# A change to a kernel

A Trainium2 kernel in raw Bass. Each change is traced through the code before it is run; then its result is given, and at the end why.

## The inputs

From the reference program:

~~~python
kernel_name = 'mk_flamingo_gated_d2_seqx_r8_9b3e4b'
~~~

The reference program's inputs, by name, type and shape:

~~~text
x: float32 [16, 128, 256]
ctx_2048: float32 [16, 128, 256]
mask_BxS2_if1: int32 [16, 128]
g_xattn: float32 [2]
g_ffn: float32 [2]
L0_xattn_ln_w: float32 [256]
L0_xattn_ln_b: float32 [256]
L0_xattn_wq: float32 [2048, 256]
L0_xattn_wq_scale: float32 []
L0_xattn_q_in_scale: float32 [256]
L0_xattn_wqx: float32 [2048, 256]
L0_xattn_wqx_scale: float32 []
L0_xattn_qx_in_scale: float32 [256]
L0_xattn_wk: float32 [1024, 256]
L0_xattn_wk_scale: float32 []
L0_xattn_k_in_scale: float32 [256]
L0_xattn_wv: float32 [1024, 256]
L0_xattn_wv_scale: float32 []
L0_xattn_v_in_scale: float32 [256]
L0_xattn_w_kv_x: float32 [2048, 256]
L0_xattn_qln_w: float32 [128]
L0_xattn_qln_b: float32 [128]
L0_xattn_kln_w: float32 [128]
L0_xattn_kln_b: float32 [128]
L0_xattn_qxln_w: float32 [128]
L0_xattn_qxln_b: float32 [128]
L0_xattn_kxln_w: float32 [128]
L0_xattn_kxln_b: float32 [128]
L0_xattn_wproj: float32 [256, 4096]
L0_xattn_proj_w_scale: float32 []
L0_xattn_proj_in_scale: float32 []
L0_xattn_proj_smooth: float32 [4096]
L0_ffn_gate_w: float32 [704, 256]
L0_ffn_up_w: float32 [704, 256]
L0_ffn_down_w: float32 [256, 704]
L0_ffn_gate_s: float32 [704]
L0_ffn_up_s: float32 [704]
L0_ffn_down_s: float32 [256]
L1_xattn_w_q: float32 [256, 256]
L1_xattn_w_k: float32 [64, 256]
L1_xattn_w_v: float32 [64, 256]
L1_xattn_w_o: float32 [256, 256]
L1_xattn_b_o: float32 [256]
L1_ffn_w_gate: float32 [256, 8]
L1_ffn_w1: float32 [8, 256, 1024]
L1_ffn_w2: float32 [8, 1024, 256]
~~~

## The kernel

This version passes the check below. Parts that the changes do not touch are left out, as marked.

~~~python
from contextlib import ExitStack
import numpy as np
import concourse.bass as bass
from concourse import mybir
F32 = mybir.dt.float32
FR = mybir.dt.float32r
BF16 = mybir.dt.bfloat16
I32 = mybir.dt.int32
U32 = mybir.dt.uint32
U16 = mybir.dt.uint16
ALU = mybir.AluOpType
ACT = mybir.ActivationFunctionType
AX = mybir.AxisListType.X
NB = 16
S = 128
H = 256
NT = NB * S
EPS = 1e-5
G = 8
N = G * NB
# ... lines 21 to 25 left out
E = 8
# ... lines 27 to 29 left out
GELU = ACT.Gelu_apprx_tanh
# ... lines 31 to 36 left out
    at, n = {}, 0
    for name in SMALL:
        at[name] = n
# ... lines 40 to 43 left out
        self.sem, self.n = sem, 0
    def up(self):
        self.n += 1
        return self.sem, 1
    def at(self):
        return self.sem, self.n
def build(nc, x, xctxT, maskT, maskrow, small, wqT, wqxT, wkT, wvT, wkvT, smooth, wprojT, gateT, upT, downT, downs,
# ... lines 51 to 53 left out
    with ctx:
        def sem(name):
            return ctx.enter_context(nc.semaphore("s_" + name))
        def psum(name, shape, dt=F32):
            return ctx.enter_context(nc.psum_tensor(name, shape, dt))
        def sbt(stack):
            def sb(name, shape, dt=F32):
                return stack.enter_context(nc.sbuf_tensor(name, shape, dt))
# ... lines 62 to 64 left out
        PA = psum("PA", [128, 1024])
        B1 = psum("B1", [128, 512])
        B2 = psum("B2", [128, 512])
        SS = psum("SS", [128, 512])
        PO = psum("PO", [128, 2, 512])
        PC = psum("PC", [128, 512])
        PT = PC[:, 256:512].bitcast(BF16)
        POa, POb = PO[:, 0, :], PO[:, 1, :]
        PAh = [PA[:, 0:512], PA[:, 512:1024]]
        sb = sbt(ctx)
        X = sb("X", [128, NB, H])
        sm = sb("sm", [128, NSMALL])
        identf = sb("identf", [128, 128])
        identb = sb("identb", [128, 128], BF16)
        negib = sb("negib", [128, 128], BF16)
        with nc.sbuf_tensor("XQ", [128, 2, 2, NT], FR) as XQ:
# ... lines 81 to 83 left out
        st = sb("st", [128, NB, 6])
        mv = sb("mv", [128, NB, 2])
        rt = sb("rt", [128, 3, NB])
        th = sb("th", [128, 4])
        cx = sb("cx", [128, 1])
        half = sb("half", [128, 12])
# ... lines 90 to 97 left out
        acs, vs, ps = Steps(s_act), Steps(s_dve), Steps(s_pool)
# ... lines 99 to 105 left out
        def root_input(v, bs):
            r = slice(bs[0], bs[-1] + 1)
            moments(v, xr, bs)
            v.tensor_scalar(rt[:, 0, r], mv[:, r, 1], EPS, None, ALU.add).then_inc(s_lguess, 1)
# ... lines 110 to 113 left out
        def scaled(v, src, dst, bs, signal=None):
# ... lines 115 to 122 left out
        s_lguess, s_lroot = sem("lguess"), sem("lroot")
        s_lnorm = sem("lnorm")
        att0 = ExitStack()
        sb = sbt(att0)
        XB = sb("XB", [128, 2, 2, NT], BF16)
# ... lines 128 to 135 left out
        sb = sbt(early)
# ... lines 137 to 139 left out
        sb = sbt(att0)
# ... lines 141 to 185 left out
        s_S, s_mx, s_ST, s_ex, s_LO, s_y0, s_ys, s_rb, s_T2, s_rt, s_C, s_add = (
# ... lines 187 to 319 left out
        def pe_trans(pe, i, turned):
# ... lines 321 to 323 left out
            for h in range(6):
                if h == 4:
                    pe.wait_ge(s_mulk, i + 1)
                dst = B1[:, 128 * h:128 * h + 128] if h < 4 else B2[:, 128 * (5 - h):128 * (5 - h) + 128]
# ... lines 328 to 331 left out
        def pe_scores(pe, i):
# ... lines 333 to 340 left out
            t.then_inc(s_S, 1)
        def pe_shifted(pe, i):
            q, k, m = QT[i % 2], KT[i % 2], mx[i % 2]
# ... lines 344 to 353 stand in the diff
            pe.wait_ge(s_vq, i + 1)
            if i == N - 1:
                pe.wait_ge(s_ex, N)
            if i:
                pe.wait_ge(s_y0, i)
# ... lines 359 to 361 left out
            t.then_inc(s_LO, 1)
        def pe_turn(pe, i):
            pe.wait_ge(s_rb, i + 1)
            if i:
                pe.wait_ge(s_add, i)
# ... lines 367 to 369 left out
        def pe_outproj(pe, i):
            g = i // NB
            pe.wait_ge(s_rt, i + 1)
# ... lines 373 to 686 left out
        def pool_quad_round(p, q4, n):
# ... lines 688 to 690 left out
            dst = XQ[:, k, c, ts] if k < 2 else XB[:, k - 2, c, ts]
# ... lines 692 to 758 left out
        def pool_attention_0(p):
            p.memset(identf[:], 0.0).then_inc(*ps.up())
            p.wait_ge(*ps.at())
            p.affine_select(out=identf[:], in_=identf[:], compare_op=ALU.not_equal, fill=1.0, base=0, pattern=[[-1, 128]],
                            channel_multiplier=1).then_inc(s_ident, 1)
# ... lines 764 to 809 left out
        sb = sbt(ctx)
        LG = sb("LG", [128, NB, E])
        tri = sb("tri", [128, 128], BF16)
        onesb = sb("onesb", [128, 128], BF16)
        order = sb("order", [128, E])
        pcol = sb("pcol", [128, 1])
        bcol = sb("bcol", [128, NB])
        spare = sb("spare", [128, E, 2])
        zrow = nc.dram_tensor("zrow", [NT, 2 * H], F32, kind="Internal").ap()
        kv_stack = ExitStack()
        sb = sbt(kv_stack)
        K6 = sb("K6", [128, G, NT], BF16)
        VS = sb("VS", [128, NB, G, 9])
        ones1 = sb("ones1", [128, 128], BF16)
        MS = sb("MS", [128, NB, 128], BF16)
# ... lines 825 to 832 left out
        sb = sbt(ffn0)
# ... lines 834 to 840 left out
        for q4 in range(4):
# ... lines 842 to 857 left out
        bank = {0: (SS, POa), 1: (POb, PC)}
        s_f, s_gh, s_gl0, s_gl1, s_fd, s_dw = (sem(n) for n in ("f", "gh", "gl0", "gl1", "fd", "dw"))
        s_xh, s_xld, s_xlp = (sem(n) for n in ("xh", "xld", "xlp"))
        s_gate, s_up, s_silu, s_hd, s_down, s_fx = (sem(n) for n in ("gate", "up", "silu", "hd", "down", "fx"))
# ... lines 862 to 866 left out
        s_qtt, s_qxt, s_qp, s_qpa, s_qr, s_ql = (sem(n) for n in ("qtt", "qxt", "qp", "qpa", "qr", "ql"))
        s_qst = [sem(f"qst{i}") for i in range(4)]
# ... lines 869 to 925 left out
        def pe_down(pe, b):
            q4, j = divmod(b, 4)
            ps_ = (B1, B2)[b % 2]
# ... lines 929 to 931 left out
            if j == 0:
                pe.wait_ge(s_hd, NI * q4 + NI)
            if b >= 2:
                pe.wait_ge(s_fx, b - 1)
# ... lines 936 to 939 left out
            t.then_inc(s_down, 1)
# ... lines 941 to 956 left out
        def pe_last_turn(pe):
            pe.wait_ge(s_xf, 6)
            pe.wait_ge(s_lnorm, layer_norm_count(1, 3))
            for c, ps_ in ((0, B1), (1, B2)):
                for j in range(4):
# ... lines 962 to 970 stand in the diff
                pe.wait_ge(s_kr, 4)
                pe.wait_ge(s_kvr, 4)
            elif q4 == 1:
                pe.wait_ge(s_qr, 2)
            elif q4 == 2:
# ... lines 976 to 982 stand in the diff
                t.then_inc(s_qtt, 1)
# ... lines 984 to 994 stand in the diff
                    t = pe.matmul(ps_, WQ[:, c, 128 * ti:128 * ti + 128], XF[:, c, 512 * q4:512 * q4 + 512], start=c == 0,
                                  stop=c == 1)
                t.then_inc(s_qp, 1)
        def pe_feed_forward_0(pe):
            pe.wait_ge(s_add, N)
# ... lines 1000 to 1013 left out
        def act_parts(a, q4):
# ... lines 1015 to 1020 left out
            a.activation(XH[q4][:], XF[:, :, q], ACT.Copy).then_inc(s_xh, 1)
        def act_gate_up_parts(a):
# ... lines 1023 to 1025 left out
            for n in range(2):
                a.activation(GH[:, n], GR[:, n], ACT.Copy).then_inc(s_gh, 1)
# ... lines 1028 to 1058 left out
        def act_query_proj(a, q4, tis=(0, 1)):
            qs = QS2[q4 % 2]
            if q4 == 0 and 0 in tis:
                a.wait_ge(s_kv, 4)
                a.wait_ge(s_ks, 64)
            if q4 >= 2 and 0 in tis:
                a.wait_ge(s_qst[q4 - 2], 32)
            for ti in tis:
                a.wait_ge(s_qp, 2 * q4 + ti + 1)
                a.activation(qs[:, ti, 0, :], proj_banks(q4)[ti], ACT.Copy).then_inc(s_qpa, 1)
                a.wait_ge(s_qr, 2 * q4 + ti + 1)
                a.activation(qs[:, ti, 1, :], RQ[ti], ACT.Copy).then_inc(s_qpa, 1)
# ... lines 1071 to 1121 left out
        def dve_masks(v):
            v.wait_ge(*vs.at())
            v.wait_ge(s_caus, 1)
            v.tensor_tensor(MS[:], mrf.rearrange("p (b m) -> p b m", m=128),
                            caus[:].unsqueeze(1).broadcast_to([128, NB, 128]), ALU.add).then_inc(*vs.up())
# ... lines 1127 to 1132 left out
        def dve_layer_scale(v, layer, q4):
            v.wait_ge(s_lroot, layer_root_count(layer, q4))
            scaled(v, xr, z_of, range(4 * q4, 4 * q4 + 4), s_lnorm)
        def dve_down(v, b):
            v.wait_ge(s_down, b + 1)
            v.tensor_tensor(X[:, b, :], (B1, B2)[b % 2][:, 0:H], X[:, b, :], ALU.add).then_inc(s_fx, 1)
            if b % 4 == 3:
                v.wait_ge(s_fx, b + 1)
        def dve_query_proj(v, q4, tis=(0, 1)):
            qs = QS2[q4 % 2]
            for ti in tis:
                v.wait_ge(s_qpa, 4 * q4 + 2 * ti + 1)
                v.tensor_tensor(RQ[ti], proj_banks(q4)[ti], qs[:, ti, 0, :], ALU.subtract).then_inc(s_qr, 1)
                v.wait_ge(s_qpa, 4 * q4 + 2 * ti + 2)
                v.tensor_tensor(qs[:, ti, 2, :], RQ[ti], qs[:, ti, 1, :], ALU.subtract).then_inc(s_ql, 1)
        def dve_feed_forward_0(v):
# ... lines 1149 to 1151 left out
            for q4 in range(4):
                for n in range(NI):
# ... lines 1154 to 1161 left out
                        dve_masks(v)
                    if q4 == 0 and n == 0:
# ... lines 1164 to 1169 stand in the diff
                        dve_query_proj(v, q4 - 2)
                if q4 in (1, 2):
# ... lines 1172 to 1174 left out
        def pool_query_stores(p, q4):
            for ti in range(2):
                p.wait_ge(s_ql, 2 * q4 + ti + 1)
                p.dma_start(qsc[:, 128 * ti:128 * ti + 128, 512 * q4:512 * q4 + 512].rearrange("a f t -> f a t"),
                            QS2[q4 % 2][:, ti]).then_inc(s_qst[q4], 16)
# ... lines 1180 to 1185 left out
        def pool_feed_forward_0(p):
            p.wait_ge(s_LO, N)
# ... lines 1188 to 1194 left out
            p.memset(caus[:], 0.0).then_inc(*ps.up())
            p.wait_ge(*ps.at())
# ... lines 1197 to 1202 stand in the diff
            pool_query_stores(p, 1)
            pool_layer_root(p, 2, 2)
            pool_layer_root(p, 2, 3)
            pool_query_stores(p, 2)
        ffn0.close()
# ... lines 1208 to 1230 stand in the diff
        s_wog = sem("wog")
        s_qg = [sem(f"qg{i}") for i in range(4)]
        s_sel, s_ot1, s_oe = (sem(n) for n in ("sel", "ot1", "oe"))
        s_vpz, s_vp, s_xb = (sem(n) for n in ("vpz", "vp", "xb"))
# ... lines 1235 to 1246 stand in the diff
            i = (n - first) // k
            return i if n >= first and (n - first) % k == 0 and i < limit else None
        def heads_at(i):
            b, d = divmod(i, 4)
            return b, 2 * d, slice(128 * b, 128 * b + 128)
        def of_block(b):
            return b // 4, slice(128 * (b % 4), 128 * (b % 4) + 128)
        def of_slots(p1):
            return p1[:].rearrange("p (h x n) -> p x h n", h=2, n=128)
        def sp_next_rows(sp, k):
            sp.wait_ge(s_lnorm, next_count(next_bs[k][-1]))
            for b in next_bs[k]:
                sp.dma_start(zrow[128 * b:128 * b + 128, 0:H], z_of(b)).then_inc(s_zr, 16)
            bs = slice(next_bs[k][0], next_bs[k][-1] + 1)
            sp.dma_start(zrow.rearrange("(b p) h -> p b h", p=128)[:, bs, H:2 * H], X[:, bs, :]).then_inc(s_zr, 16)
            sp.dma_start(out.rearrange("b p h -> p b h")[:, bs, :], X[:, bs, :]).then_inc(s_out, 16)
        def sp_maxima(sp, b):
            sp.wait_ge(s_mte, b + 1)
            for half in range(2):
                sp.dma_start(Q6[64 * half + 48:64 * half + 49, of_block(b)[0], :, of_block(b)[1]],
                             MT[b % 2][16 * half:16 * half + 16, :]).then_inc(s_mr[b % 2], 16)
        def sp_queries(sp, q4, half):
            if half == 0:
                sp.wait_ge(s_qst[q4], 32)
            for z in range(NP):
                r0 = 64 * half + 8 * z
                src = qsc[QPART[z]].rearrange("(a h d) t -> h d a t", h=2, d=8)[half]
                sp.dma_start(Q6[r0:r0 + 8, q4, :, :], src[:, :, 512 * q4:512 * q4 + 512]).then_inc(
                    s_qg[q4], 16)
        def sp_attention_1(sp):
            sp.wait_ge(s_hd, 12)
            for half in range(2):
                sp_queries(sp, 0, half)
            sp.wait_ge(s_hd, 24)
            for half in range(2):
                sp_queries(sp, 1, half)
            for n in range(LAST):
                b = every(n, 4, 5, NB)
                if b is not None:
# ... lines 1286 to 1298 stand in the diff
        def pe_raw(pe, i):
            b, g0, tok_ = heads_at(i)
            if i == 0:
# ... lines 1302 to 1339 stand in the diff
                    r = slice(64 * half, 64 * half + 8 * NP + 1)
                    o = 512 * half + 256 * g2
                    t = pe.matmul(STB[:, o:o + 256], K6[r, g, tok_], Q6[r, of_block(b)[0], 2 * g:2 * g + 2, of_block(b)[1]], start=True, stop=True)
# ... lines 1343 to 1369 stand in the diff
                t = pe.transpose(TR[u % 2][:, o:o + 128], OTS[u % 2][:, 128 * j:128 * j + 128], identf[:])
# ... lines 1371 to 1377 stand in the diff
        def pe_out_proj(pe, b):
            pe.wait_ge(s_oe, b + 1)
# ... lines 1380 to 1383 left out
            for c in range(2):
                t = pe.matmul(PC[:, 0:H], AOT[:, c, :], WO[:, c, :], start=c == 0, stop=c == 1)
            t.then_inc(s_C, 1)
# ... lines 1387 to 1395 stand in the diff
                pe.wait_ge(s_lg, b - 3)
            for c in range(2):
                t = pe.transpose(next_bank(b)[:, 128 * c:128 * c + 128], z_of(b)[:, 128 * c:128 * c + 128], identf[:])
# ... lines 1399 to 1451 stand in the diff
            pe_out_turn(pe, 15)
            pe_out_proj(pe, 15)
            for b in (12, 13, 14):
                pe_next_turn(pe, b)
            for b in (12, 13, 14):
                pe_logits(pe, b)
            pe_next_turn(pe, 15)
            pe_logits(pe, 15)
        def act_max_turned(a, b):
# ... lines 1461 to 1480 stand in the diff
                a.wait_ge(s_C, N + b)
            a.activation(AOT[:].rearrange("p c n -> p (c n)"), SS[:, 0:256], ACT.Copy).then_inc(s_oe, 1)
        def act_next_turn(a, b):
            a.wait_ge(s_nt, b + 1)
            a.activation(XF[:, :, 128 * b:128 * b + 128], next_bank(b)[:, 0:256].rearrange("p (c n) -> p c n", c=2),
                         ACT.Copy).then_inc(s_xt, 1)
# ... lines 1487 to 1515 stand in the diff
            act_split_w1(a, 0, 0)
            act_next_turn(a, 15)
        def dve_maximum_1(v, i):
            b, d = divmod(i, 4)
# ... lines 1520 to 1533 stand in the diff
                v.wait_ge(s_ot1, b - 1)
            o = AO[b % 2][:, 128 * hb:128 * hb + 128].rearrange("p (y h d) -> p h y d", y=8, h=2)
            v.tensor_tensor(o, t4[:, :, :, 0:8], rl[:].unsqueeze(3).broadcast_to([128, 2, 8, 8]), ALU.mult).then_inc(s_y0, 1)
        def dve_residual_1(v, b):
            v.wait_ge(s_C, N + b + 1)
            v.wait_ge(s_xb, b + 1)
            v.scalar_tensor_tensor(out=X[:, b, :], in0=PC[:, 0:H], scalar=th[:, 1:2], in1=X[:, b, :], op0=ALU.mult,
                                   op1=ALU.add).then_inc(s_add, 1)
# ... lines 1542 to 1550 stand in the diff
                t = v.scalar_tensor_tensor(out=z_of(b), in0=X[:, b, :], scalar=mv[:, b, 0:1],
                                           in1=rt[:, 1, b:b + 1].broadcast_to([128, H]), op0=ALU.subtract, op1=ALU.mult)
# ... lines 1553 to 1565 stand in the diff
        def dve_attention_1(v):
            for i in range(8):
# ... lines 1568 to 1583 stand in the diff
                if b is not None:
                    dve_logits(v, b)
                if n in (73, 74):
                    dve_logits(v, n - 65)
# ... lines 1588 to 1615 stand in the diff
            dve_compare(v, range(4, 12))
            for b in range(NB - 4, NB):
                dve_logits(v, b)
        def pool_values(p, b):
# ... lines 1620 to 1622 left out
            if b >= 2:
                p.wait_ge(s_LO, N + 4 * b - 4)
            p.tensor_copy(V1[b % 2][:, :, 0:9], VS[:, b]).then_inc(s_vp, 1)
        def pool_bias(p, b):
            if b == 0:
                p.wait_ge(s_mask, 1)
            p.tensor_tensor(X[:, b, :], X[:, b, :], BO[:], ALU.add).then_inc(s_xb, 1)
        def pool_select(p, i):
            p.wait_ge(s_ex, N + i + 1)
            p1 = P1[i % 4][:].rearrange("p (h n) -> p h n", n=128)
            p.affine_select(out=p1, in_=p1, compare_op=ALU.is_ge, fill=0.0, base=0, pattern=[[0, 8], [1, 128]],
                            channel_multiplier=-1).then_inc(s_sel, 1)
        def pool_next_root(p, k):
            root_power(p, layer_root_count(3, k), next_bs[k])
        def pool_routing_constants(p):
            p.memset(trif, 1.0).then_inc(*ps.up())
# ... lines 1639 to 1654 stand in the diff
                b = every(n, 4, 7, NB)
                if b:
                    pool_values(p, b)
                b = every(n, 4, 8, NB)
# ... lines 1659 to 1668 left out
        sb = sbt(moe)
# ... lines 1670 to 1676 left out
        W8 = sb("W8", [128, E, 2])
# ... lines 1678 to 1691 left out
        HF = [sb(f"HF{i}", [128, 2, CAP]) for i in range(2)]
        HH, HL = (sb(f"HT{n}", [128, 8, CAP], FR) for n in "HL")
        EO = [sb(f"EO{i}", [128, 2, H]) for i in range(2)]
        W1H, W1L = ([sb(f"W1{n}0", [128, 2, FF], FR), w] for n, w in (("H", W1H1), ("L", W1L1)))
# ... lines 1696 to 1705 stand in the diff
        s_d = [sem(f"d{i}") for i in range(3)]
        s_st = [sem("st0"), sem("st1")]
# ... lines 1708 to 1714 left out
        def after_attention_1(e):
            e.wait_ge(s_lg, NB)
            e.wait_ge(s_xt, NB)
        def sp_load_w(sp, x_):
            i = x_ % 2
            if x_ == 0:
                sp.wait_ge(s_ST, N + N1)
# ... lines 1722 to 1726 left out
        def sp_experts(sp):
# ... lines 1728 to 1731 left out
            sp.wait_ge(s_st[1], 32 * E // 2)
            sp.wait_ge(s_out, 16 * len(next_bs))
# ... lines 1734 to 1740 stand in the diff
            else:
                pe.matmul(locs[:, 0:E * n], tri[:], OHB[:, blocks(0)], start=True, stop=False)
            for d in range(1, n):
                t = pe.matmul(locs[:, E * (b0 + d):E * (b0 + n)], onesb[:], R[:, b0:b0 + n - d, 2, :], start=False, stop=d == n - 1)
            if k == 0:
                for b in SETS[0]:
                    t = pe.matmul(locs[:, E * n:128], onesb[:], be(R[:, b, 2, :], NB - n), start=b == 0, stop=False)
            t.then_inc(s_who, 1)
# ... lines 1749 to 1755 stand in the diff
                for z in range(2):
                    t = pe.matmul(who[z], A[:, b, 128 * z:128 * z + 128], R[:, b].rearrange("p k e -> p (k e)"), start=b == 0,
# ... lines 1758 to 1768 left out
        def pe_tokens_turn(pe, x_):
# ... lines 1770 to 1773 left out
            for c in range(2):
                for s2 in range(2):
                    t = pe.transpose(POa[:, 256 * c + 128 * s2:256 * c + 128 * s2 + 128], D[x_ % 3][:, s2, 128 * c:128 * c + 128],
                                     identf[:])
# ... lines 1778 to 1784 stand in the diff
            if n >= 2:
                pe.wait_ge(s_silu, F24 + n - 1)
# ... lines 1787 to 1793 left out
        def pe_output(pe, x_):
            i = x_ % 2
            if x_:
                pe.wait_ge(s_fx, F16 + 2 * x_)
            else:
# ... lines 1799 to 1805 stand in the diff
                    for k, (a, b) in enumerate(((HH, W2H), (HL, W2H), (HH, W2L))):
                        t = pe.matmul(ps_[:, 0:H], a[:, ff, 128 * s2:128 * s2 + 128], b[i][:, ff, :], start=ff == 0 and k == 0,
                                      stop=ff == 7 and k == 2)
                t.then_inc(s_down, 1)
# ... lines 1810 to 1821 left out
        def act_split_w1(a, x_, z):
# ... lines 1823 to 1827 left out
            a.activation(W1H[i][:].rearrange("p c n -> p (c n)")[:, s_], W1[i][:].rearrange("p c n -> p (c n)")[:, s_],
                         ACT.Copy).then_inc(s_wh, 1)
        def act_split_w2(a, x_):
            i = x_ % 2
            for z in range(2):
                s_ = slice(1024 * z, 1024 * z + 1024)
                if x_ >= 2 and z == 0:
                    a.wait_ge(s_down, F16 + 2 * x_ - 2)
                a.activation(W2H[i][:].rearrange("p c n -> p (c n)")[:, s_], W2[i][:].rearrange("p c n -> p (c n)")[:, s_],
                             ACT.Copy).then_inc(s_wh, 1)
        def act_tokens(a, x_):
# ... lines 1839 to 1841 left out
            a.activation(DH[x_ % 2][:].rearrange("p c s -> p (c s)"), POa, ACT.Copy).then_inc(s_xt, 1)
        def act_gelu(a, x_, f2):
            n = 4 * x_ + f2
            hf = HF[n % 2][:].rearrange("p f s -> p (f s)")
# ... lines 1846 to 1852 stand in the diff
            a.activation(HH[:, 2 * f2:2 * f2 + 2, :].rearrange("p f s -> p (f s)"), hf, ACT.Copy).then_inc(s_hi, 1)
# ... lines 1854 to 1868 left out
        def dve_weights(v):
            v.wait_ge(s_exp, 1)
            v.tensor_reduce(SUM, L2[:], AX, ALU.add).then_inc(*vs.up())
# ... lines 1872 to 1921 left out
        def dve_routing(v):
# ... lines 1923 to 1926 left out
            for z in range(2):
# ... lines 1928 to 1930 left out
                v.scalar_tensor_tensor(out=TI[:, :, z], in0=w[:, 0:E], scalar=128.0, in1=TU[:, :, z], op0=ALU.mult,
                                       op1=ALU.add).then_inc(*vs.up())
# ... lines 1933 to 1935 left out
            for z in range(2):
                v.tensor_tensor(TU[:, :, z], who[z][:, 2 * E:3 * E], spare[:, :, z], ALU.mult).then_inc(*vs.up())
            v.tensor_tensor(TI[:], TI[:], spare[:], ALU.add).then_inc(*vs.up())
# ... lines 1939 to 1950 left out
        def dve_tokens(v, x_):
            i = x_ % 2
            v.wait_ge(s_xt, F16 + x_ + 1)
# ... lines 1954 to 1957 left out
        def dve_hidden_lower(v, x_, f2):
# ... lines 1959 to 1961 left out
            if x_ and f2 == 0:
                v.wait_ge(s_down, F16 + 2 * x_)
            v.tensor_tensor(hl, HF[n % 2][:].rearrange("p f s -> p (f s)"), hh, ALU.subtract).then_inc(s_hd, 1)
        def dve_output(v, x_):
            i = x_ % 2
            if x_ >= 2:
# ... lines 1968 to 1974 stand in the diff
            dve_routing(v)
# ... lines 1976 to 1985 left out
        def pool_slots(p):
            p.wait_ge(s_ST, N + N1)
            p.iota(si[:], pattern=[[1, CAP]], base=0, channel_multiplier=0).then_inc(*ps.up())
            p.wait_ge(*ps.at())
            p.tensor_copy(slots[:], si[:]).then_inc(s_slots, 1)
        def pool_gather(p, x_):
            i = x_ % 3
            if x_ == 0:
                p.wait_ge(s_idx, 1)
                p.wait_ge(s_zr, 16 * (NB + len(next_bs)))
            if x_ >= 3:
                p.wait_ge(s_nt, F16 + x_ - 2)
                p.wait_ge(s_fx, F16 + 2 * (x_ - 3) + 2)
# ... lines 1999 to 2001 left out
        def pool_split_w(p, x_):
            i = x_ % 2
            if x_ >= 2:
                p.wait_ge(s_down, F16 + 2 * x_ - 2)
# ... lines 2006 to 2109 left out
~~~

## The check

Each version is built for the chip and then run in the instruction-level simulator with its race detector on. The run must end, and the outputs must be finite and agree with the reference within bounds. A version can fail by a data race, a semaphore race, a deadlock, NaN or inf, wrong values, a read of memory that it has not written, or a refusal by the build. The simulator fills memory that was never written with NaN and refuses most reads of bytes that still belong to an earlier tile. The race detector takes semaphore waits and drains, with what follows from them, as order. Queue order serves between TensorE's matmuls and transposes, except in the row-tile case below; on another engine it does not order a compute instruction's write after an earlier compute instruction's read, whatever the distance. It also counts as data races, when nothing orders them, two engines on one PSUM bank and 32-partition quadrant, reads included; two matmuls from different row tiles of one tiling mode into one bank and quadrant; and two Pool instructions in which different Q7 cores both read or both write the same 16 partitions, the cores being counted from each operand's start partition. A wait on an engine's compute instruction covers its earlier compute instructions. Most reads of SBUF or PSUM bytes last written under another tensor's name are refused, padding included.

## Change 1, to the kernel above

~~~diff
--- before.py
+++ after.py
@@ -344,10 +344,10 @@
             pe.wait_ge(s_mx, i + 1)
             for z in range(2):
                 pe.matmul(SS[:, 256 * z:256 * z + 256], k[:, 128 * z:128 * z + 128], q[:, 256 * z:256 * z + 256],
-                          start=True, stop=False)
-                for h in (2 * z, 2 * z + 1):
-                    t = pe.matmul(SS[:, 128 * h:128 * h + 128], m[:, h:h + 1].broadcast_to([128, 128]), negib[:],
-                                  start=False, stop=h % 2 == 1)
+                          start=z == 0, stop=False)
+            for h in range(4):
+                t = pe.matmul(SS[:, 128 * h:128 * h + 128], m[:, h:h + 1].broadcast_to([128, 128]), negib[:],
+                              start=False, stop=h == 3)
             t.then_inc(s_ST, 1)
         def pe_weigh(pe, i):
             p, v = PP[i % 2], (V[i % 7], VR1[i % 4])
@@ -962,9 +962,9 @@
                     t = pe.transpose(ps_[:, 128 * j:128 * j + 128], z_of(12 + j)[:, 128 * c:128 * c + 128], identf[:])
                 t.then_inc(s_tz, 1)
         def turn_banks(q4):
-            return (SS[:], PC[:]) if q4 == 2 else (B1[:], B2[:]) if q4 == 3 else PAh
+            return (SS[:], PC[:]) if q4 >= 2 else PAh
         def proj_banks(q4):
-            return (POa, POb) if q4 == 2 else (SS[:], PC[:]) if q4 == 3 else PAh
+            return (SS[:], PC[:]) if q4 >= 2 else PAh
         def pe_query_turn(pe, q4):
             pe.wait_ge(s_lnorm, layer_norm_count(2, q4))
             if q4 == 0:
@@ -976,7 +976,7 @@
                 pe.wait_ge(s_mte, 1)
                 pe.wait_ge(s_hd, 24)
             else:
-                pe.wait_ge(s_fx, 16)
+                pe.wait_ge(s_qr, 6)
             for c, ps_ in enumerate(turn_banks(q4)):
                 for j in range(4):
                     t = pe.transpose(ps_[:, 128 * j:128 * j + 128], z_of(4 * q4 + j)[:, 128 * c:128 * c + 128], identf[:])
@@ -984,11 +984,6 @@
         def pe_query_proj(pe, q4):
             if q4 == 0:
                 pe.wait_ge(s_wq, 16)
-            if q4 == 2:
-                pe.wait_ge(s_silu, 24)
-                pe.wait_ge(s_hd, 24)
-            if q4 == 3:
-                pe.wait_ge(s_mte, 2)
             pe.wait_ge(s_qxt, 2 * q4 + 2)
             for ti, ps_ in enumerate(proj_banks(q4)):
                 for c in range(2):
@@ -1164,6 +1159,8 @@
                         dve_layer_root(v, 3)
                     if q4 == 0 and n == 1:
                         dve_layer_scale(v, 1, 3)
+                    if q4 == 1 and n == 2:
+                        dve_routing_constants(v)
                     if q4 > 1 and n == 1:
                         dve_layer_scale(v, 2, q4 - 2)
                     if q4 > 1 and n == 5:
@@ -1197,6 +1194,7 @@
             p.affine_select(out=caus[:], in_=caus[:], compare_op=ALU.is_ge, fill=NEG, base=0, pattern=[[-1, 128]],
                             channel_multiplier=1).then_inc(s_caus, 1)
             pool_parts(p, 3)
+            pool_routing_constants(p)
             pool_layer_root(p, 2, 0)
             pool_query_stores(p, 0)
             pool_layer_root(p, 2, 1)
@@ -1208,23 +1206,22 @@
         att1 = ExitStack()
         sb = sbt(att1)
         WO = sb("WO", [128, 2, H])
+        fill0 = sb("fill0", [128, 4096])
         V1 = [sb(f"V1{i}", [128, G, 32]) for i in range(2)]
-        fill2 = sb("fill2", [128, 1024])
+        OTS = [sb(f"OTS{i}", [128, 512]) for i in range(2)]
         AO = [sb(f"AO{i}", [128, H]) for i in range(2)]
         AOT = sb("AOT", [128, 2, 128])
         rl = sb("rl", [128, 2, 8])
         WG = sb("WG", [128, 2, E])
-        fill0 = sb("fill0", [128, 736])
-        OTS = [sb(f"OTS{i}", [128, 512]) for i in range(2)]
-        fill3 = sb("fill3", [128, 3072])
+        fill1 = sb("fill1", [128, 736])
         P1 = [sb(f"P1{i}", [128, 1024]) for i in range(4)]
-        fill1 = sb("fill1", [128, 768])
+        fill2 = sb("fill2", [128, 768])
         Q6 = sb("Q6", [128, 4, 16, 512], BF16)
         mxb = [sb(f"mxb{i}", [128, 32], BF16) for i in range(2)]
         MT = [sb(f"MT{i}", [32, 128], BF16) for i in range(2)]
-        ti = sb("ti", [128, 128], I32)
-        trif = ti[:].bitcast(F32)
-        OT = [B1, B2]
+        ti = sb("ti", [128, 192], I32)
+        trif = ti[:, 0:128].bitcast(F32)
+        OT = B1
         TR = [SS, PC]
         STB = PO[:].rearrange("p a n -> p (a n)")
         N1 = NB * 4
@@ -1235,12 +1232,18 @@
         s_mt, s_mte = sem("mt"), sem("mte")
         s_mr = [sem("mr0"), sem("mr1")]
         s_nt, s_xt, s_lgp, s_lg, s_zr = (sem(n) for n in ("nt", "xt", "lgp", "lg", "zr"))
-        s_rcp, s_rcd, s_out = sem("rcp"), sem("rcd"), sem("out")
+        s_rcp, s_out = sem("rcp"), sem("out")
         next_bs = [range(0, 4), range(4, 8), range(8, 12), range(12, 15), range(15, 16)]
         NEXT = {32: 0, 48: 1, 64: 2}
         LAST = N1 + 11
         def next_count(b):
-            return 8 + (b // 4 + 1 if b < 8 else b - 5 if b < 12 else 7 + (b == 15))
+            return 8 + (b + 1 if b < 12 else 13 + (b == 15))
+        def raw_bank(i, half):
+            return PAh[half] if i < 8 else (B2[:], PAh[0], PAh[1])[(2 * (i - 8) + half) % 3]
+        def maxima_read(i, half):
+            return N + 2 * i + half + 1
+        def maxima_bank(b):
+            return OT if b else SS
         def next_bank(b):
             return PC if b < 8 else (PAh[0], PAh[1], POa, POb)[b % 4]
         def every(n, k, first, limit):
@@ -1286,13 +1289,12 @@
                     sp_maxima(sp, b)
                     if 2 <= b < 6:
                         sp_queries(sp, 1 + b // 2, b % 2)
-                if n == 14:
-                    sp.wait_ge(s_down, 16)
-                    sp.wait_ge(s_qst[3], 32)
+                if n == 12:
+                    sp.wait_ge(s_qp, 8)
                     sp.dma_start(WO[:], w1o.rearrange("(c p) n -> p c n", p=128)).then_inc(s_wog, 16)
                     sp.dma_start(WG[:], wgate.rearrange("(c p) n -> p c n", p=128)).then_inc(s_wog, 16)
-                if n - 2 in NEXT and n < 64:
-                    sp_next_rows(sp, NEXT[n - 2])
+                if n - 7 in NEXT and n < 64:
+                    sp_next_rows(sp, NEXT[n - 7])
             sp_load_w(sp, 0)
             for k in range(2, 5):
                 sp_next_rows(sp, k)
@@ -1302,38 +1304,38 @@
                 pe.wait_ge(s_qr, 4)
                 pe.wait_ge(s_mask, 1)
                 pe.wait_ge(s_kg, 16 * 2 * (NP + 1))
-            else:
-                pe.wait_ge(s_mx, N + i)
+            elif i < 8:
+                pe.wait_ge(s_mx, maxima_read(i - 1, 1))
+            if i == 8:
+                pe.wait_ge(s_fx, 16)
             if i % 16 == 0:
                 pe.wait_ge(s_qg[b // 4], 16 * 2 * NP)
             for half in range(2):
-                pe.matmul(PAh[half], identb[:], MS[:, b, :].unsqueeze(1).broadcast_to([128, 4, 128]), start=True, stop=False)
+                if i >= 8:
+                    pe.wait_ge(s_mx, maxima_read(i, half) - 3)
+                pe.matmul(raw_bank(i, half), identb[:], MS[:, b, :].unsqueeze(1).broadcast_to([128, 4, 128]), start=True, stop=False)
             for m in range(8):
                 half, g2, pp = m % 2, m // 4, m // 2 % 2
                 r = slice(64 * half, 64 * half + 8)
                 o = 128 * (2 * g2 + pp)
-                t = pe.matmul(PAh[half][:, o:o + 128], Q6[r, of_block(b)[0], 2 * (g0 + g2) + pp, of_block(b)[1]], K6[r, g0 + g2, tok_],
-                              start=False, stop=m >= 6)
+                t = pe.matmul(raw_bank(i, half)[:, o:o + 128], Q6[r, of_block(b)[0], 2 * (g0 + g2) + pp, of_block(b)[1]],
+                              K6[r, g0 + g2, tok_], start=False, stop=m >= 6)
             t.then_inc(s_S, 1)
         def pe_max_turn(pe, b):
-            pe.wait_ge(s_mx, N + 4 * b + 4)
+            pe.wait_ge(s_mx, maxima_read(4 * b + 3, 1))
             if b:
                 pe.wait_ge(s_mte, b)
             else:
                 pe.wait_ge(s_silu, 23)
-            if b == 2:
-                pe.wait_ge(s_qr, 8)
-            if b >= 3:
-                pe.wait_ge(s_y0, N + 2 * b - 5)
-            pe.matmul(SS[0:32, 256:384], mxb[b % 2][:], negib[:], start=True, stop=True).then_inc(s_mt, 1)
+            if b >= 2:
+                pe.wait_ge(s_rt, N + 4 * b - 6)
+            pe.matmul(maxima_bank(b)[0:32, 256:384], mxb[b % 2][:], negib[:], start=True, stop=True).then_inc(s_mt, 1)
         def pe_shifted_1(pe, i):
             b, g0, tok_ = heads_at(i)
             if i % 4 == 0:
                 pe.wait_ge(s_mr[b % 2], 32 * (b // 2 + 1))
             if i:
                 pe.wait_ge(s_ex, N + i)
-            else:
-                pe.wait_ge(s_qr, 6)
             for g2 in range(2):
                 g = g0 + g2
                 for half in range(2):
@@ -1343,27 +1345,25 @@
             t.then_inc(s_ST, 1)
         def pe_weigh_1(pe, i):
             b, g0, tok_ = heads_at(i)
-            u, e = divmod(i, 2)
             if i % 4 == 0:
                 pe.wait_ge(s_vp, b + 1)
-            if u >= 2 and e == 0:
-                pe.wait_ge(s_rt, N + u - 1)
+                pe.wait_ge(s_mte, min(b + 2, NB))
+            if i:
+                pe.wait_ge(s_rt, N + i)
             pe.wait_ge(s_sel, i + 1)
             for x_ in range(4):
-                t = pe.matmul(OT[u % 2][32 * x_:32 * x_ + 32, 256 * e:256 * e + 256], V1[b % 2][:, g0 + x_ // 2, :],
+                t = pe.matmul(OT[32 * x_:32 * x_ + 32, 0:256], V1[b % 2][:, g0 + x_ // 2, :],
                               of_slots(P1[i % 4])[:, x_], start=True, stop=True)
             t.then_inc(s_LO, 1)
         def pe_turn_1(pe, u):
             b = u // 2
-            pe.wait_ge(s_rt, N + u + 1)
-            if u % 2 == 0:
-                pe.wait_ge(s_mte, min(b + 3, NB))
-                if b:
-                    pe.wait_ge(s_oe, b)
+            pe.wait_ge(s_rt, N + 2 * u + 2)
+            if u < 2:
+                pe.wait_ge(s_qr, 7 + u)
+            if u % 2 == 0 and b:
+                pe.wait_ge(s_oe, b)
             if u % 2 and b:
                 pe.wait_ge(s_add, N + b)
-            if u % 2 and b >= 5:
-                pe.wait_ge(s_xt, min(b - 4, 8))
             for j in range(4):
                 e, half = divmod(j, 2)
                 o = 256 * half + 128 * e
@@ -1371,7 +1371,6 @@
             t.then_inc(s_T2, 1)
         def pe_out_turn(pe, b):
             pe.wait_ge(s_y0, N + 2 * b + 2)
-            pe.wait_ge(s_mte, min(b + 4, NB))
             for c in range(2):
                 t = pe.transpose(SS[:, 128 * c:128 * c + 128], AO[b % 2][:, 128 * c:128 * c + 128], identf[:])
             t.then_inc(s_ot1, 1)
@@ -1387,9 +1386,9 @@
         def pe_next_turn(pe, b):
             pe.wait_ge(s_lnorm, next_count(b))
             if b < 8:
-                pe.wait_ge(s_add, N + b + 5)
+                pe.wait_ge(s_y0, N + 2 * b + 12)
             elif b % 4 < 2:
-                pe.wait_ge(s_mx, N + N1)
+                pe.wait_ge(s_mx, maxima_read(N1 - 1, 1))
             else:
                 pe.wait_ge(s_ex, N + N1)
             if b >= 12:
@@ -1399,53 +1398,52 @@
             t.then_inc(s_nt, 1)
         def pe_logits(pe, b):
             pe.wait_ge(s_xt, b + 1)
-            if b < 8:
-                pe.wait_ge(s_y0, N + 2 * b + 12)
             for c in range(2):
                 t = pe.matmul(next_bank(b)[:, 256:256 + E], XF[:, c, 128 * b:128 * b + 128], WG[:, c, :], start=c == 0, stop=c == 1)
             t.then_inc(s_lgp, 1)
         def pe_attention_1(pe):
             for i in range(8):
                 pe_down(pe, 8 + i)
+                pe_raw(pe, i)
+                if i == 4:
+                    pe_max_turn(pe, 0)
+                if i == 5:
+                    pe_query_turn(pe, 2)
                 if i == 7:
                     pe_query_proj(pe, 2)
-                pe_raw(pe, i)
-                if i == 5:
-                    pe_max_turn(pe, 0)
-                    pe_query_turn(pe, 2)
             for n in range(8, LAST):
                 if n < N1:
                     pe_raw(pe, n)
                 if 0 <= n - 8 < N1:
                     pe_shifted_1(pe, n - 8)
-                b = every(n, 4, 5, NB)
+                if 0 <= n - 10 < N1:
+                    pe_weigh_1(pe, n - 10)
+                b = every(n, 4, 4, NB)
                 if b is not None:
                     pe_max_turn(pe, b)
-                if n == 8:
+                if n == 10:
                     pe_query_turn(pe, 3)
-                if n == 10:
+                if n == 11:
                     pe_query_proj(pe, 3)
-                if 0 <= n - 11 < N1:
-                    pe_weigh_1(pe, n - 11)
+                b = every(n, 4, 16, NB)
+                if b is not None:
+                    pe_out_turn(pe, b)
+                b = every(n, 4, 36, 8)
+                if b is not None:
+                    pe_next_turn(pe, b)
+                u = every(n, 2, 13, 2 * NB)
+                if u is not None:
+                    pe_turn_1(pe, u)
                 b = every(n, 4, 37, 8)
                 if b is not None:
                     pe_logits(pe, b)
                 if 72 <= n < 76:
                     pe_logits(pe, n - 64)
-                b = every(n, 4, 17, NB)
-                if b is not None:
-                    pe_out_turn(pe, b)
                 b = every(n, 4, 18, NB)
                 if b is not None:
                     pe_out_proj(pe, b)
-                b = every(n, 4, 35, 8)
-                if b is not None:
-                    pe_next_turn(pe, b)
                 if 70 <= n < 74:
                     pe_next_turn(pe, n - 62)
-                u = every(n, 2, 14, 2 * NB)
-                if u is not None:
-                    pe_turn_1(pe, u)
             pe_logits(pe, 11)
             pe_turn_1(pe, 31)
             pe_queue_places(pe, 0)
@@ -1461,20 +1459,21 @@
             a.wait_ge(s_mt, b + 1)
             if b >= 2:
                 a.wait_ge(s_mr[b % 2], 32 * (b // 2))
-            a.activation(MT[b % 2][:], SS[0:32, 256:384], ACT.Copy).then_inc(s_mte, 1)
+            a.activation(MT[b % 2][:], maxima_bank(b)[0:32, 256:384], ACT.Copy).then_inc(s_mte, 1)
         def act_expo_1(a, i):
             b = i // 4
             a.wait_ge(s_ST, N + i + 1)
             if i >= 4:
                 a.wait_ge(s_LO, N + i - 3)
             a.activation(P1[i % 4][:], STB, ACT.Exp, bias=mcf[:, b:b + 1], scale=SC1).then_inc(s_ex, 1)
-        def act_evac_out(a, u):
-            a.wait_ge(s_LO, N + 2 * u + 2)
-            if u == 0:
-                a.wait_ge(s_ql, 8)
-            if u >= 2:
+        def act_evac_out(a, i):
+            u, e = divmod(i, 2)
+            a.wait_ge(s_LO, N + i + 1)
+            if i == 0:
+                a.wait_ge(s_down, 16)
+            if u >= 2 and e == 0:
                 a.wait_ge(s_T2, N + u - 1)
-            a.activation(OTS[u % 2][:], OT[u % 2][:], ACT.Copy).then_inc(s_rt, 1)
+            a.activation(OTS[u % 2][:, 256 * e:256 * e + 256], OT[:, 0:256], ACT.Copy).then_inc(s_rt, 1)
         def act_out_turn(a, b):
             a.wait_ge(s_ot1, b + 1)
             if b:
@@ -1487,29 +1486,29 @@
         def act_attention_1(a):
             act_max_turned(a, 0)
             act_query_turn(a, 2)
-            act_query_proj(a, 2)
+            act_query_proj(a, 2, (0,))
             for n in range(8, LAST):
-                b = every(n, 4, 18, NB)
+                b = every(n, 4, 17, NB)
                 if b is not None:
                     act_out_turn(a, b)
-                b = every(n, 4, 36, 8)
+                b = every(n, 4, 37, 8)
                 if b is not None:
                     act_next_turn(a, b)
                 if 71 <= n < 75:
                     act_next_turn(a, n - 63)
+                if n == 8:
+                    act_query_proj(a, 2, (1,))
                 if 0 <= n - 8 < N1:
                     act_expo_1(a, n - 8)
-                if n == 8:
+                b = every(n, 4, 4, NB)
+                if b:
+                    act_max_turned(a, b)
+                if 0 <= n - 10 < N1:
+                    act_evac_out(a, n - 10)
+                if n == 10:
                     act_query_turn(a, 3)
-                b = every(n, 4, 5, NB)
-                if b is not None:
-                    act_max_turned(a, b)
-                if n in (10, 11):
-                    act_query_proj(a, 3, (n - 10,))
-                u = every(n, 2, 13, 2 * NB)
-                if u is not None:
-                    act_evac_out(a, u)
-            act_evac_out(a, 31)
+                if n in (11, 12):
+                    act_query_proj(a, 3, (n - 11,))
             act_out_turn(a, 15)
             for b in (12, 13, 14):
                 act_next_turn(a, b)
@@ -1520,14 +1519,14 @@
             v.wait_ge(s_S, N + i + 1)
             if d == 0 and b >= 2:
                 v.wait_ge(s_mt, b - 1)
-            v.tensor_reduce(mxb[b % 2][:].rearrange("p (h a) -> p h a", h=2)[:, :, 4 * d:4 * d + 4],
-                            PA[:].rearrange("p (h a m) -> p h a m", h=2, m=128), AX, ALU.max).then_inc(s_mx, 1)
+            for half in range(2):
+                o = 16 * half + 4 * d
+                v.tensor_reduce(mxb[b % 2][:, o:o + 4], raw_bank(i, half).rearrange("p (a m) -> p a m", m=128), AX,
+                                ALU.max).then_inc(s_mx, 1)
         def dve_normalise(v, u):
             b, hb = divmod(u, 2)
             t4 = TR[u % 2][:].rearrange("p (h y c) -> p h y c", h=2, c=32)
             v.wait_ge(s_T2, N + u + 1)
-            if u == 0:
-                v.wait_ge(s_qst[3], 32)
             v.reciprocal(rl[:], t4[:, :, :, 8]).then_inc(*vs.up())
             v.wait_ge(*vs.at())
             if hb == 0 and b >= 2:
@@ -1542,9 +1541,16 @@
         def dve_logits(v, b):
             v.wait_ge(s_lgp, b + 1)
             v.tensor_copy(LG[:, b, :], next_bank(b)[:, 256:256 + E]).then_inc(s_lg, 1)
+        def dve_next_stats(v, b):
+            v.wait_ge(s_add, N + b + 1)
+            v.bn_stats(st[:, b, :], X[:, b, :]).then_inc(*vs.up())
         def dve_next_root(v, k):
-            v.wait_ge(s_add, N + next_bs[k][-1] + 1)
-            root_input(v, next_bs[k])
+            r = slice(next_bs[k][0], next_bs[k][-1] + 1)
+            v.wait_ge(*vs.at())
+            for b in next_bs[k]:
+                v.bn_aggr(mv[:, b, :], st[:, b, :]).then_inc(*vs.up())
+            v.wait_ge(*vs.at())
+            v.tensor_scalar(rt[:, 0, r], mv[:, r, 1], EPS, None, ALU.add).then_inc(s_lguess, 1)
         def dve_next_scale(v, k, bs):
             v.wait_ge(s_lroot, layer_root_count(3, k))
             for b in bs:
@@ -1553,13 +1559,13 @@
             t.then_inc(s_lnorm, 1)
         def dve_routing_constants(v):
             v.memset(onesb[:], 1.0)
-            v.wait_ge(s_rcp, 1)
-            v.tensor_copy(tri[:], trif).then_inc(s_rcd, 1)
-            for n_, dst in enumerate((order[:], bcol[:], pcol[:], spare[:].rearrange("p e z -> p (e z)"))):
-                v.wait_ge(s_rcp, n_ + 2)
-                v.tensor_copy(dst, ti[:, 0:dst.shape[1]]).then_inc(s_rcd, 1)
+            v.wait_ge(s_rcp, 2)
+            v.tensor_copy(tri[:], trif)
+            for dst, at in ((order[:], 128), (bcol[:], 128 + E), (pcol[:], 128 + E + NB),
+                            (spare[:].rearrange("p e z -> p (e z)"), 129 + E + NB)):
+                v.tensor_copy(dst, ti[:, at:at + dst.shape[1]])
         def dve_clear_values(v):
-            v.wait_ge(s_qst[2], 32)
+            v.wait_ge(s_down, 16)
             for v1 in V1:
                 t = v.memset(v1[:], 0.0)
             t.then_inc(s_vpz, 1)
@@ -1568,16 +1574,12 @@
                 dve_down(v, 8 + i)
                 if i % 4 == 3:
                     dve_layer_root(v, 2 + i // 4)
-                if i == 7:
-                    dve_query_proj(v, 2)
                 dve_maximum_1(v, i)
                 if i == 4:
                     dve_layer_scale(v, 2, 2)
-            dve_layer_scale(v, 2, 3)
+            dve_query_proj(v, 2, (0,))
             for n in range(8, LAST):
-                if n == 40:
-                    dve_routing_constants(v)
-                u = every(n, 2, 15, 2 * NB)
+                u = every(n, 2, 14, 2 * NB)
                 if u is not None:
                     dve_normalise(v, u)
                 b = every(n, 4, 38, 8)
@@ -1588,28 +1590,33 @@
                 b = every(n, 4, 19, NB)
                 if b is not None:
                     dve_residual_1(v, b)
+                    dve_next_stats(v, b)
                 if n < N1:
                     dve_maximum_1(v, n)
-                if n == 9:
+                if n == 8:
                     dve_clear_values(v)
-                if n in (10, 11):
-                    dve_query_proj(v, 3, (n - 10,))
+                    dve_query_proj(v, 2, (1,))
+                    dve_layer_scale(v, 2, 3)
+                if n in (11, 12):
+                    dve_query_proj(v, 3, (n - 11,))
                 if n in NEXT:
                     dve_next_root(v, NEXT[n])
-                if n in (34, 50):
-                    dve_next_scale(v, NEXT[n - 2], next_bs[NEXT[n - 2]])
+                for k in range(2):
+                    if 16 * k + 34 <= n < 16 * k + 38:
+                        dve_next_scale(v, k, (n - 12 * k - 34,))
                 if 67 <= n < 71:
                     dve_next_scale(v, 2, (n - 59,))
             dve_logits(v, 10)
             dve_logits(v, 11)
             dve_choose(v, 0)
             dve_residual_1(v, 14)
-            dve_normalise(v, 30)
+            dve_next_stats(v, 14)
             dve_next_root(v, 3)
             dve_normalise(v, 31)
             dve_next_scale(v, 3, next_bs[3])
             dve_queue_places(v, 0)
             dve_residual_1(v, 15)
+            dve_next_stats(v, 15)
             dve_next_root(v, 4)
             dve_compare(v, range(0, 4))
             dve_next_scale(v, 4, next_bs[4])
@@ -1639,16 +1646,15 @@
             p.wait_ge(*ps.at())
             p.affine_select(out=trif, in_=trif, compare_op=ALU.is_gt, fill=0.0, base=0, pattern=[[1, 128]],
                             channel_multiplier=-1).then_inc(s_rcp, 1)
-            for n_, (n, base, step, cm) in enumerate(((E, E, -1, 0), (NB, 0, 1, 0), (1, 0, 1, 1), (2 * E, NT, 128, 1))):
-                p.wait_ge(s_rcd, n_ + 1)
-                p.iota(ti[:, 0:n], pattern=[[step, n]], base=base, channel_multiplier=cm).then_inc(s_rcp, 1)
+            for at, n, base, step, cm in ((128, E, E, -1, 0), (128 + E, NB, 0, 1, 0), (128 + E + NB, 1, 0, 1, 1),
+                                          (129 + E + NB, 2 * E, NT, 128, 1)):
+                t = p.iota(ti[:, at:at + n], pattern=[[step, n]], base=base, channel_multiplier=cm)
+            t.then_inc(s_rcp, 1)
         def pool_attention_1(p):
             for n in range(LAST):
-                if n == 40:
-                    pool_routing_constants(p)
                 if 0 <= n - 8 < N1:
                     pool_select(p, n - 8)
-                if n == 10:
+                if n == 9:
                     pool_values(p, 0)
                 if n == 12:
                     pool_query_stores(p, 3)
@@ -1696,10 +1702,10 @@
         W2H, W2L = ([sb(f"W2{n}0", [128, 8, H], FR), w] for n, w in (("H", W2H1), ("L", W2L1)))
         MX, SUM, REST, LOC, WGT = (rm[:, i, :] for i in range(5))
         OHB = R[:, :, 2, :]
-        locs = B1[:, 0:128]
+        locs = B2[:, 0:128]
         SETS = (range(0, 12), range(12, NB))
-        who = (B2[:, 0:3 * E], PC[:, 0:3 * E])
-        whose = (B2[:, 3 * E:6 * E], PC[:, 3 * E:6 * E])
+        who = (B1[:, 0:3 * E], PC[:, 0:3 * E])
+        whose = (B1[:, 3 * E:6 * E], PC[:, 3 * E:6 * E])
         s_slots, s_sub, s_exp, s_oh, s_A, s_who, s_idx, s_wgt, s_hi, s_whose = (
             sem(n) for n in ("slots", "sub", "exp", "oh", "A", "who", "idx", "wgt", "hi", "whose"))
         s_e = [sem("e0"), sem("e1")]
@@ -1734,7 +1740,7 @@
         def pe_queue_places(pe, k):
             pe.wait_ge(s_oh, 2 * k + 1)
             if k == 0:
-                pe.wait_ge(s_rt, N + 31)
+                pe.wait_ge(s_mx, maxima_read(N1 - 1, 1))
             n, b0 = len(SETS[k]), SETS[k][0]
             if k:
                 pe.matmul(locs[:, E * b0:128], tri[:], OHB[:, blocks(1)], start=False, stop=False)
@@ -1749,7 +1755,7 @@
         def pe_who(pe, k):
             pe.wait_ge(s_oh, 2 * k + 2)
             if k == 0:
-                pe.wait_ge(s_rt, N + 32)
+                pe.wait_ge(s_rt, N + N1)
                 pe.wait_ge(s_add, N + NB)
             for b in SETS[k]:
                 pe.wait_ge(s_A, b + 1)
@@ -1778,7 +1784,7 @@
             t.then_inc(s_nt, 1)
         def pe_hidden_1(pe, x_, f2):
             i, n = x_ % 2, 4 * x_ + f2
-            ps_ = (SS, B1)[n % 2]
+            ps_ = (SS, B2)[n % 2]
             if f2 == 0:
                 pe.wait_ge(s_wl, F16 + 2 * x_ + 2)
                 pe.wait_ge(s_lg, F16 + x_ + 1)
@@ -1799,7 +1805,7 @@
                 pe.wait_ge(s_wgt, 2)
             pe.wait_ge(s_w3, F16 + 2 * x_ + 2)
             for s2 in range(2):
-                ps_ = (B2, PC)[s2]
+                ps_ = (B1, PC)[s2]
                 for ff in range(8):
                     if s2 == 0 and ff % 2 == 0:
                         pe.wait_ge(s_hd, F24 + 4 * x_ + ff // 2 + 1)
@@ -1846,7 +1852,7 @@
             a.wait_ge(s_gate, F24 + n + 1)
             if n >= 2:
                 a.wait_ge(s_hd, F24 + n - 1)
-            a.activation(hf, (SS, B1)[n % 2][:], GELU).then_inc(s_silu, 1)
+            a.activation(hf, (SS, B2)[n % 2][:], GELU).then_inc(s_silu, 1)
             a.wait_ge(s_silu, F24 + n + 1)
             if x_ and f2 == 0:
                 a.wait_ge(s_down, F16 + 2 * x_)
@@ -1968,7 +1974,7 @@
                 v.wait_ge(s_st[i], 32 * (x_ // 2))
             for z in range(2):
                 v.wait_ge(s_down, F16 + 2 * x_ + z + 1)
-                v.scalar_tensor_tensor(out=EO[i][:, z, :], in0=(B2, PC)[z][:, 0:H], scalar=W8[:, x_, z:z + 1],
+                v.scalar_tensor_tensor(out=EO[i][:, z, :], in0=(B1, PC)[z][:, 0:H], scalar=W8[:, x_, z:z + 1],
                                        in1=D[x_ % 3][:, z, H:2 * H], op0=ALU.mult, op1=ALU.add).then_inc(s_fx, 1)
         def dve_experts(v):
             after_attention_1(v)
~~~

### Trace

1. The hunks, in order.
- `pe_shifted`: `start=z == 0`; the four `negib` matmuls move into one loop. Bank SS.
- `turn_banks`/`proj_banks`: SS and PC for q4 2 and 3. `pe_query_turn(3)` waits `s_qr` 6. Three projection waits go.
- Routing constants move into feed-forward 0 on DVE and Pool. `ti` grows to 192 columns; `s_rcd` goes.
- att1 layout: `fill0` of 4096 columns, V1 and OTS moved, `OT = B1`.
- New `raw_bank`, `maxima_read`, `maxima_bank`, `next_count`. `s_mx` rises twice per i.
- SP: WO and WG load at n=12 after `s_qp` 8; rows leave 7 trips after NEXT.
- PE, ACT and DVE schedules are renumbered; evacuation is per i; moments are split.
- MoE: B1 and B2 swap roles.

2. `pe_shifted`. Does z=1 without start add to stale data? The z=0 start clears the bits of SS over all four quadrants and sets only columns 0:256. The Trainium skill's PSUM page says a matmul without `first_mm` overwrites where the bit is clear, so z=1 overwrites 256:512 and the four `negib` matmuls then add. The values are right.

3. Query banks. `pe_query_turn(2)` follows raw 5 and waits `s_mte` 1 and `s_hd` 24, so the max turn in SS and the feed-forward use of SS, PO and PC are done. Projection 2 waits `s_qxt` 6, the evacuation of the same banks. Turn 3 waits `s_qr` 6, which follows ACT's `s_qpa` reads. Projection 3 waits `s_qxt` 8. Then `pe_turn_1(0)` in SS waits `s_qr` 7 and turn 1 in PC waits 8. PO no longer holds a projection, so the `s_qr` 6 wait dropped from `pe_shifted_1(0)` has nothing left to guard.

4. Raw banks. i=8 half 0 takes B2 and waits `s_mx` N+14; B2's last down result is covered by `s_fx` 16. Half 1 takes PAh[0] and waits N+15, exactly the read of i=7 half 0. i=9 half 0 takes PAh[1], waits N+16, the read of i=7 half 1. i=9 half 1 takes B2, waits N+17, the read of i=8 half 0. i=63 half 1 is index 111, 111 % 3 = 0, so B2; it waits three reads back, its previous holder. Row tiles 0 and 64 meet in one bank only across these waits.

5. B1 holds `OT[:, 0:256]` and the maxima at `[0:32, 256:384]`. Can PE write maxima while ACT evacuates quadrant 0? `pe_max_turn(b)` comes at n=4b+4, just after weigh 4b-6, and waits `s_rt` N+4b-6, i.e. evacuation 4b-7. Evacuation 4b-6 looks exposed. On ACT, though, `act_max_turned(b)` stands before `act_evac_out(n - 10)` in that trip and waits `s_mt` b+1. For b=2: n=12, weigh 2, max turn 2 after `s_rt` N+2, ACT reads maxima, then evacuates i=2. The next weigh waits `s_rt` N+3, which covers both ACT reads. At b=1 no weigh has happened, and weigh 0 waits `s_mte` 2. No overlap remains.

6. Deadlock at the start. ACT at n=8 needs `s_qr` 6 from DVE n=8, which follows maximum 8, which needs raw 8, first on PE in that trip. Pool's `pool_query_stores(p, 2)` ends on `s_ql` 6 from the same DVE trip, then select 0 and values at n=9; weigh 0 is at n=10. PE turn 3 at n=10 needs layer scale (2, 3), DVE n=8, whose root stands before the stores on Pool. ACT turns at n=10 after evacuation 0, which weigh 0 precedes. SP at n=12 waits `s_qp` 8, PE n=11; shifted 4 at PE n=12 needs maxima 1, sent at SP n=9. No cycle.

7. Steady state for block b: turns 2b and 2b+1 at 4b+13 and 4b+15, normalises at +14 and +16, out turn +16, ACT copy +17, projection +18, residual +19. SS: turn 2b+2 at 4b+17 waits `s_oe` b+1. PC: turn 2b+3 at 4b+19 waits `s_add` N+b+1. Next turn b at 4b+36 waits `s_y0` N+2b+12, the read of turn 2b+11 in PC; logits at +37 wait `s_xt`. The projection at +38 rewrites PC while DVE may read logits; its four lines after the `s_oe` wait are left out, and both versions meet it at +38.

8. Tail. The last n is 74. Weigh and evacuation 63 fall at 73, turn 30 at 73, normalise 30 at 74, so only turn 31 and normalise 31 follow the loop; the removed calls match. Residual 14 and 15 each get their stats. Roots at 32, 48 and 64 follow stats 3, 7 and 11 at 31, 47 and 63, with `vs.at()` waited. Norm counts: twelve single scales, then 13 and 14, matching `next_count`.

9. Layout. New bytes before P1: 2048+16384+2048+4096+2048+1024+64+64+2944 = 30720. Old: 2048+2048+4096+2048+1024+64+64+2944+4096+12288 = 30720. P1, Q6, mxb and MT stay put. Old waits `s_qst[2]`, `s_qst[3]` and `s_ql` 8 guarded offsets 2048 to 18432, now `fill0`. V1 and OTS lie in the old `fill3` range and wait `s_down` 16; AO follows through `s_T2`. WO waits `s_qp` 8, and WG's load follows all downs on PE too.

10. `ti` is now written during feed-forward 0, while the ffn0 tensors are in use. Does a ffn0 tensor lie there? The ffn0 allocations are left out, so this cannot be shown either way. Inside, indices reach 128+8+16+1+16 = 169 of 192. Every iota has its own columns, the last increment makes `s_rcp` 2, and a wait on it covers the earlier ones. `memset` to `affine_select` has its wait. No WAR is left for `s_rcd`.

11. MoE swap. Queue places in B2 wait the last maximum; `who` in B1 waits `s_rt` N+64. Hidden and output banks swap consistently with their ACT and DVE readers.

12. Forecast: no printed line yields a failure. The riskiest new access is the max turn into B1 beside `act_evac_out`, closed by `a.wait_ge(s_mt, b + 1)` ahead of it on ACT. What stays open is the early use of `ti`, which may lie over unprinted ffn0 space, a possible race. A pass is expected.

Verdict before the run: it passes the check (chance of passing: 75 in 100).

### Result

The version passed the check. It also gave the right result on a Trainium2 chip.

## Why change 1 passed

A near version failed with a data race:

~~~text
PsumBankConflict: PSUM bank conflict (core 0): PE WRITE(PA) and the earlier PE WRITE(PA) both use PSUM bank 0, partitions 0-31, and nothing orders them: the earlier instruction is PE instruction #7896 and engine PE is only synchronized with PE instructions through #7888. PSUM collision: two Tensor Engine matmuls from different row tiles (stationary operands at SBUF partitions 0 and 64, tiling mode 32x128) write the same PSUM bank quadrant (partitions 0-127 and 0-127) without ordering. The PE array runs different row tiles of one tiling mode concurrently; on trn2 this is NRT error 1004 (PSUM_COLLISION) at 4 or more fp32 columns per matmul and silently wrong sums at 1-2 columns.
[cut]
~~~

From that version to this one (the hunks that bear on the fault; 17 others are left out):

~~~diff
--- before.py
+++ after.py
@@ -1241,8 +1239,10 @@
         def next_count(b):
             return 8 + (b + 1 if b < 12 else 13 + (b == 15))
-        def maxima_read(i, g2):
-            return N + 2 * i + g2 + 1
+        def raw_bank(i, half):
+            return PAh[half] if i < 8 else (B2[:], PAh[0], PAh[1])[(2 * (i - 8) + half) % 3]
+        def maxima_read(i, half):
+            return N + 2 * i + half + 1
         def maxima_bank(b):
-            return SS if b < 2 else OT[0]
+            return OT if b else SS
         def next_bank(b):
             return PC if b < 8 else (PAh[0], PAh[1], POa, POb)[b % 4]
@@ -1305,17 +1305,21 @@
                 pe.wait_ge(s_mask, 1)
                 pe.wait_ge(s_kg, 16 * 2 * (NP + 1))
+            elif i < 8:
+                pe.wait_ge(s_mx, maxima_read(i - 1, 1))
+            if i == 8:
+                pe.wait_ge(s_fx, 16)
             if i % 16 == 0:
                 pe.wait_ge(s_qg[b // 4], 16 * 2 * NP)
-            for g2 in range(2):
-                if i:
-                    pe.wait_ge(s_mx, maxima_read(i - 1, g2))
-                pe.matmul(PAh[g2], identb[:], MS[:, b, :].unsqueeze(1).broadcast_to([128, 4, 128]), start=True, stop=False)
-                for m in range(4):
-                    pp, half = divmod(m, 2)
-                    r = slice(64 * half, 64 * half + 8)
-                    o = 256 * half + 128 * pp
-                    t = pe.matmul(PAh[g2][:, o:o + 128], Q6[r, of_block(b)[0], 2 * (g0 + g2) + pp, of_block(b)[1]],
-                                  K6[r, g0 + g2, tok_], start=False, stop=pp == 1)
-                t.then_inc(s_S, 1)
+            for half in range(2):
+                if i >= 8:
+                    pe.wait_ge(s_mx, maxima_read(i, half) - 3)
+                pe.matmul(raw_bank(i, half), identb[:], MS[:, b, :].unsqueeze(1).broadcast_to([128, 4, 128]), start=True, stop=False)
+            for m in range(8):
+                half, g2, pp = m % 2, m // 4, m // 2 % 2
+                r = slice(64 * half, 64 * half + 8)
+                o = 128 * (2 * g2 + pp)
+                t = pe.matmul(raw_bank(i, half)[:, o:o + 128], Q6[r, of_block(b)[0], 2 * (g0 + g2) + pp, of_block(b)[1]],
+                              K6[r, g0 + g2, tok_], start=False, stop=m >= 6)
+            t.then_inc(s_S, 1)
         def pe_max_turn(pe, b):
             pe.wait_ge(s_mx, maxima_read(4 * b + 3, 1))
@@ -1516,11 +1517,11 @@
         def dve_maximum_1(v, i):
             b, d = divmod(i, 4)
+            v.wait_ge(s_S, N + i + 1)
             if d == 0 and b >= 2:
                 v.wait_ge(s_mt, b - 1)
-            for g2 in range(2):
-                o = 4 * d + 2 * g2
-                v.wait_ge(s_S, N + 2 * i + g2 + 1)
-                v.tensor_reduce(mxb[b % 2][:].rearrange("p (h a) -> p h a", h=2)[:, :, o:o + 2],
-                                PAh[g2].rearrange("p (h a m) -> p h a m", h=2, m=128), AX, ALU.max).then_inc(s_mx, 1)
+            for half in range(2):
+                o = 16 * half + 4 * d
+                v.tensor_reduce(mxb[b % 2][:, o:o + 4], raw_bank(i, half).rearrange("p (a m) -> p a m", m=128), AX,
+                                ALU.max).then_inc(s_mx, 1)
         def dve_normalise(v, u):
             b, hb = divmod(u, 2)
~~~

The easiest place to break is `pe_raw`, where heads stand on SBUF partitions 0 and 64 (`r = slice(64 * half, 64 * half + 8)`), so consecutive matmuls are different row tiles. The message gives the rule: two row tiles of one tiling mode must not write one PSUM bank and quadrant without ordering. The Trainium skill's PSUM page agrees, and queue order is not enough.

The near version wrote `PAh[g2][:, o:o + 128]` with `o = 256 * half + 128 * pp`: both halves went into one bank, at different columns, with no wait between them. The message names PA, bank 0, partitions 0 and 64, mode 32x128. The pair is likely two neighbouring `half` matmuls of that loop.

This version writes `raw_bank(i, half)[:, o:o + 128]`. Within a trip the halves have separate banks: `PAh[half]` for i below 8, then two consecutive indices modulo 3. The rotation later hands a bank to the other half: i=8 half 1 takes PAh[0], last used by i=7 half 0. `pe.wait_ge(s_mx, maxima_read(i, half) - 3)` then asks for N+15, exactly that bank's DVE read, which itself followed the completed matmuls through `s_S`. i=9 half 0 takes PAh[1] at N+16, and half 1 takes B2 at N+17. The kernel before the change had the same separation, through `PAh[half]`.

The trace in hindsight. Step 4 decided it: its wait values N+14 to N+17 and index 111 recount correctly, and it closes reuse of a bank by the other row tile. It leaves implicit that the two halves of one trip never share a bank, which is what the near version broke. Step 12 ranked the max turn into B1 as riskiest instead. Step 10 rested on left-out ffn0 allocations and step 7 on left-out lines of `pe_out_proj`; the pass settles in the simulator that neither the early `ti` writes nor the reuse of PC is reported as a race.

To carry over. When a change moves matmuls of one tiling mode whose stationary operands start at different partitions such as 0 and 64, check that each row tile has its own PSUM bank or quadrant, and that a bank and quadrant passing from one row tile to the other does so behind a semaphore wait or an explicit drain, since disjoint columns and queue order do not separate them.
